# A change to a kernel

A Trainium2 kernel in Tile. Each change is traced through the code before it is run; then its result is given, and at the end why.

## The kernel

This version passes the check below. Parts that the changes do not touch are left out, as marked.

~~~python
import math
from contextlib import ExitStack
import concourse.bass as bass
import concourse.tile as tile
from concourse import mybir
from concourse._compat import with_exitstack
from concourse.masks import make_identity, make_upper_triangular
# ... lines 8 to 13 stand in the diff
PSUM = bass.MemoryType.PSUM
DRAM = bass.MemoryType.DRAM
P = 128
N, D, E = 3125, 96, 100000
NB = 25
NP = NB * P
EP, EC = 125, 800
GC = 8
GE = GC * P
NG = (E + NB * GE) // GE
NCH = NG * GC
HC = 4
REC = 8
SRC0 = 1600
AW = NP + 64
COLS = [(j * 512, min(512, NP - j * 512)) for j in range(7)]
KG = 5
FAR = 1 << 17
# ... lines 32 to 40 stand in the diff
    dram = ctx.enter_context(tc.tile_pool(name="dram", bufs=1, space=DRAM))
    small = ctx.enter_context(tc.tile_pool(name="small", bufs=2))
    A = dram.tile([NP, AW], F32, name="A")
    B = dram.tile([NP, NP], F32, name="B")
    recs = dram.tile([P * NCH, REC], F32, name="recs")
    Pt = dram.tile([NP, D], F32, name="Pt")
    Qt = dram.tile([NP, D], F32, name="Qt")
    Sd = dram.tile([NP, 2 * D], F32, name="Sd")
    ident = const.tile([P, P], F32, name="ident")
    make_identity(nc, ident)
    ones = const.tile([P, P], F32, name="ones")
    V.memset(ones, 1.0)
    lane = const.tile([P, P], F16, name="lane")
    G.iota(lane, pattern=[[1, P]], base=0, channel_multiplier=0, allow_small_or_imprecise_dtypes=True)
    part = const.tile([P, 1], F32, name="part")
    G.iota(part, pattern=[[0, 1]], base=0, channel_multiplier=1, allow_small_or_imprecise_dtypes=True)
    def load(name, shape, ap, dt=F32):
        t = const.tile(shape, dt, name=name)
        nc.sync.dma_start(t, ap)
        return t
    def column(name):
        return load("c_" + name, [D, 1], a[name].rearrange("(p o) -> p o", o=1))
    def spread(name, n=D):
        ap = a[name]
        return load("s_" + name, [P, n], bass.AP(tensor=ap.tensor, offset=ap.offset, ap=[[0, P], [1, n]]))
    def rsqrt(v, name, rows=P):
        n = v.shape[1]
        y = small.tile([P, n], F32, name=name, tag=f"rs_y{n}")[:rows]
        t = small.tile([P, n], F32, name=name + "_t", tag=f"rs_t{n}")[:rows]
        S.activation(t, v, AF.Sqrt)
        V.reciprocal(y, t)
        V.tensor_mul(t, y, y)
        V.tensor_mul(t, t, v)
        V.tensor_scalar(t, t, -0.5, 1.5, ALU.mult, ALU.add)
        V.tensor_mul(y, y, t)
        return y
    same = const.tile([P, NG], F32, name="same")
    row_out = const.tile([P, NG], I32, name="row_out")
    row_in = const.tile([P, NG], I32, name="row_in")
    W_edge = load("W_edge", [4, D], a["L2_gnn_W_edge"])
    b_edge = column("L2_gnn_b_edge")
    edge_mv = const.tile([D, 2], F32, name="edge_mv")
    with tc.tile_pool(name="sort", bufs=1) as sp, tc.tile_pool(name="sortw", bufs=2) as wp, \
            tc.tile_pool(name="sortp", bufs=1, space=PSUM) as pp, \
            tc.tile_pool(name="edgep", bufs=3, space=PSUM) as ep:
        di = sp.tile([EP, EC], I32, name="di")
        si = sp.tile([EP, EC], I32, name="si")
        ea = sp.tile([EP, EC * 4], F32, name="ea")
        nc.sync.dma_start(di, a["dst"].rearrange("(p c) -> p c", p=EP))
        nc.sync.dma_start(si, a["src"].rearrange("(p c) -> p c", p=EP))
        nc.sync.dma_start(ea, a["edge_attr_4"].rearrange("(p c) k -> p (c k)", p=EP))
        empty = sp.tile([P, NCH * REC], F32, name="empty")
        G.memset(empty, -1.0)
        nc.scalar.dma_start(recs.rearrange("(p s) k -> p (s k)", p=P), empty)
        tri = sp.tile([P, P], F32, name="tri")
        make_upper_triangular(nc, tri, val=1.0, diag=False)
        blk = sp.tile([EP, EC], F32, name="blk")
        ti = sp.tile([EP, EC], I32, name="ti")
        V.tensor_scalar(ti, di, 7, None, ALU.arith_shift_right)
        V.tensor_copy(blk, ti)
        rec = sp.tile([EP, EC, REC], F32, name="rec")
        V.tensor_copy(rec[:, :, 0:4], ea.rearrange("p (c k) -> p c k", k=4))
        V.tensor_scalar(rec[:, :, 4], si, -float(SRC0), None, ALU.add)
        ti2 = sp.tile([EP, EC], I32, name="ti2")
        V.tensor_scalar(ti2, di, 127, None, ALU.bitwise_and)
        V.tensor_copy(rec[:, :, 5], ti2)
        V.memset(rec[:, :, 6:8], 0.0)
        cnt = sp.tile([EP, NB], F32, name="cnt")
        slot = sp.tile([EP, EC], F32, name="slot")
        onesE = sp.tile([EP, EC], F32, name="onesE")
# ... lines 111 to 120 left out
        ptot = pp.tile([P, NB], F32, name="ptot")
        T.matmul(ptot, ones[:EP, :], cnt, start=True, stop=True)
        pbef = pp.tile([EP, NB], F32, name="pbef")
        T.matmul(pbef, tri[:EP, :EP], cnt, start=True, stop=True)
        ng = sp.tile([P, NB], F32, name="ng")
        ngi = sp.tile([P, NB], I32, name="ngi")
# ... lines 127 to 131 left out
        gb = sp.tile([P, NB + 1], F32, name="gb")
        V.memset(gb[:, 0:1], 0.0)
        V.tensor_tensor_scan(gb[:, 1:], ones[:, :NB], ng, 0.0, ALU.mult, ALU.add)
        off = sp.tile([EP, NB], F32, name="off")
# ... lines 136 to 140 left out
        slot_i = sp.tile([EP, EC], I32, name="slot_i")
        addr = sp.tile([EP, EC], I32, name="addr")
# ... lines 143 to 153 left out
        gi = sp.tile([P, NG + 1], F32, name="gi")
        G.iota(gi, pattern=[[1, NG + 1]], base=0, channel_multiplier=0, allow_small_or_imprecise_dtypes=True)
        gblk = sp.tile([P, NG + 1], F32, name="gblk")
# ... lines 157 to 161 left out
        gt = sp.tile([P, NG], F32, name="gt")
        gu = sp.tile([P, NG], F32, name="gu")
# ... lines 164 to 168 left out
        stats = sp.tile([D, 200, 6], F32, name="stats")
        for i in range(20):
            et = wp.tile([4, 5000], F32, name="et")
            nc.sync.dma_start(et, a["edge_attr_T"][:, i * 5000:(i + 1) * 5000])
            for j in range(10):
                ps = ep.tile([D, 500], F32, name="eps")
                T.matmul(ps, W_edge, et[:, j * 500:(j + 1) * 500], start=True, stop=True)
                r = wp.tile([D, 500], F32, name="er", bufs=3)
# ... lines 177 to 179 left out
    acc = None
    with tc.tile_pool(name="count", bufs=1) as cp, tc.tile_pool(name="onehot", bufs=12) as hp, \
            tc.tile_pool(name="acc", bufs=3) as ap_, tc.tile_pool(name="countp", bufs=8, space=PSUM) as pp:
        rec = cp.tile([P, NCH, REC], F32, name="rec")
        nc.sync.dma_start(rec.rearrange("p c k -> p (c k)"), recs.rearrange("(p c) k -> p (c k)", p=P))
        node = cp.tile([P, NP], F16, name="node")
        G.iota(node, pattern=[[1, NP]], base=-SRC0, channel_multiplier=0, allow_small_or_imprecise_dtypes=True)
        acc = cp.tile([P, AW], F32, name="acc0")
# ... lines 188 to 191 left out
                o = hp.tile([P, NP], F16, name="hs")
                V.tensor_scalar(o, node, rec[:, c, 4:5], None, ALU.is_equal)
                hs.append(o)
                o = hp.tile([P, P], F16, name="hd")
                V.tensor_scalar(o, lane, rec[:, c, 5:6], None, ALU.is_equal)
                hd.append(o)
            new = ap_.tile([P, AW], F32, name="acc")
            G.memset(new[:, NP:], 0.0)
            for j, (c0, w) in enumerate(COLS):
                ps = pp.tile([P, 512], F32, name="cps")[:, :w]
# ... lines 202 to 209 left out
    nodes = ctx.enter_context(tc.tile_pool(name="nodes", bufs=1))
    work = ctx.enter_context(tc.tile_pool(name="work", bufs=2))
    LAST = N - (NB - 1) * P
    x = nodes.tile([P, NB, D], F32, name="x")
    h = nodes.tile([P, NB, D], F32, name="h")
    big = nodes.tile([P, NB, D], F32, name="big")
# ... lines 216 to 218 left out
    def over_d(t, b0=0, nb=NB):
        return t[:, b0:b0 + nb, None].to_broadcast([P, nb, D])
    def over_b(t, nb=NB):
        return t[:, None, :].to_broadcast([P, nb, D])
    def layernorm_relu():
        m = small.tile([P, NB], F32, name="ln_m")
        v = small.tile([P, NB], F32, name="ln_v")
        V.tensor_reduce(m, x, AX.X, ALU.add)
        V.tensor_scalar(m, m, 1.0 / D, None, ALU.mult)
        V.tensor_sub(h, x, over_d(m))
        S.activation(big, h, AF.Square)
        V.tensor_reduce(v, big, AX.X, ALU.add)
        V.tensor_scalar(v, v, 1.0 / D, LN_EPS, ALU.mult, ALU.add)
        r = rsqrt(v, "ln_r")
        V.scalar_tensor_tensor(h, h, 0.0, over_d(r), ALU.max, ALU.mult)
    def transposed(pool, pp, src, name):
        t = pool.tile([D, NP], F32, name=name)
        for c0, w in COLS:
            ps = pp.tile([P, 512], F32, name="tps", tag="row")[:D, :w]
            for s in range(w // P):
                T.transpose(ps[:, s * P:(s + 1) * P], src[:, c0 // P + s, :], ident)
            S.activation(t[:, c0:c0 + w], ps, AF.Copy)
        return t
    def hop(table, stream, pp, lhs, consume, kept=None, look=None, loops=False):
        for j, (c0, w) in enumerate(COLS):
# ... lines 244 to 260 left out
    def load_piece(pool, table, j, kg, name="piece"):
        c0, w = COLS[j]
# ... lines 263 to 266 left out
    def rows_of(pp, zT, w, rhs):
        ps = pp.tile([P, 4, P], F32, name="rps", tag="row", bufs=2)[:, :w // P, :rhs.shape[1]]
        for s in range(w // P):
            T.matmul(ps[:, s, :], zT[:, s * P:(s + 1) * P], rhs, start=True, stop=True)
        return ps
    layernorm_relu()
    cnt_dst = nodes.tile([P, NB], F32, name="cnt_dst")
    cnt_src = nodes.tile([P, NB], F32, name="cnt_src")
    with tc.tile_pool(name="l0", bufs=1) as lp, tc.tile_pool(name="l0u", bufs=2) as up, \
            tc.tile_pool(name="l0s", bufs=4) as stream, tc.tile_pool(name="l0p", bufs=2, space=PSUM) as pp:
        dp = lp.tile([P, NB, len(COLS)], F32, name="dp")
        nc.sync.dma_start(dp, A[:, NP:NP + len(COLS)].rearrange("(b p) c -> p b c", p=P))
        V.tensor_reduce(cnt_dst, dp, AX.X, ALU.add)
        dc = lp.tile([P, NB], F32, name="dc")
        V.tensor_scalar(dc, cnt_dst, 1.0, None, ALU.max)
        V.tensor_copy(dc, rsqrt(dc, "rs_dc"))
        kept = {(0, kg): load_piece(lp, A, 0, kg, name=f"kept{kg}") for kg in range(NB // KG)}
        raw = lp.tile([P, NB, D + 1], F32, name="raw")
# ... lines 285 to 287 left out
        def first(j, c0, w, ps):
            zT = work.tile([P, 512], F32, name="zT")[:D + 1, :w]
            S.activation(zT, ps[0], AF.Copy)
            V.tensor_copy(raw[:, c0 // P:(c0 + w) // P, :], rows_of(pp, zT, w, ident[:D + 1, :D + 1]))
# ... lines 292 to 295 left out
                ps = pp.tile([P, 4, P], F32, name="btp", bufs=2)[:, :w // P, :]
# ... lines 297 to 305 left out
        dr = lp.tile([P, NB], F32, name="dr")
        sc = lp.tile([P, NB], F32, name="sc")
        V.tensor_scalar(dr, cnt_src, 1.0, None, ALU.max)
        V.tensor_scalar(dr, rsqrt(dr, "rs_dr"), BETA, None, ALU.mult)
        V.tensor_mul(sc, dr, dc)
        V.tensor_scalar(dr, dr, 1.0 / THETA, None, ALU.mult)
        hs = lp.tile([P, NB, D], F32, name="hs0")
# ... lines 313 to 317 left out
        for step in range(1, K_HOPS):
            last = step == K_HOPS - 1
            new = x if last else up.tile([P, NB, D + 1], F32, name="u")[:, :, :D]
            def onward(j, c0, w, ps):
                b0, nb = c0 // P, w // P
                zT = work.tile([P, 512], F32, name="zT")[:D, :w]
                S.activation(zT, ps[0], AF.Copy)
                t = work.tile([P, 4, D], F32, name="wt")[:, :nb, :]
                V.tensor_mul(t, rows_of(pp, zT, w, ident[:D, :D]), over_d(dr if last else sc, b0, nb))
                V.tensor_add(new[:, b0:b0 + nb, :], t, (x if last else hs)[:, b0:b0 + nb, :])
# ... lines 328 to 330 left out
    W1 = load("W_l1", [D, D], a["L1_gnn_W"])
    b1 = spread("L1_gnn_b")
    with tc.tile_pool(name="l1", bufs=1) as lp, tc.tile_pool(name="l1s", bufs=6) as stream, \
            tc.tile_pool(name="l1p", bufs=2, space=PSUM) as pp:
        hT = transposed(lp, pp, h, "hT")
        ex = lp.tile([P, NB, D], F32, name="ex")
        em = lp.tile([P, NB, D], F32, name="em")
# ... lines 338 to 340 left out
        def attend(j, c0, w, ps):
            b0, nb = c0 // P, w // P
            den = work.tile([P, 512], F32, name="den")[:D, :w]
            V.tensor_scalar(den, ps[1], 1e-30, None, ALU.max)
            V.reciprocal(den, den)
            zT = work.tile([P, 512], F32, name="zT")[:D, :w]
            V.tensor_mul(zT, ps[0], den)
            V.tensor_add(zT, zT, hT[:, c0:c0 + w])
            t = work.tile([P, 4, D], F32, name="wt")[:, :nb, :]
            V.tensor_add(t, rows_of(pp, zT, w, W1), over_b(b1, nb))
            V.tensor_add(x[:, b0:b0 + nb, :], x[:, b0:b0 + nb, :], t)
        hop(B, stream, pp, [em, ex], attend)
    layernorm_relu()
    Wn = load("W_node", [D, D], a["L2_gnn_W_node"])
    Wm = [load(f"W_msg{i}", [D, D], a["L2_gnn_W_msg"][i * D:(i + 1) * D]) for i in range(3)]
    bn_, gn, en = column("L2_gnn_b_node"), column("L2_gnn_g_node"), column("L2_gnn_beta_node")
    ge, ee = column("L2_gnn_g_edge"), column("L2_gnn_beta_edge")
    gm, bm = spread("L2_gnn_g_msg"), spread("L2_gnn_beta_msg")
    b_msg = load("b_msg", [1, D], a["L2_gnn_b_msg"].rearrange("(o d) -> o d", o=1))
    def affine(mv, g_, b_, name):
        v = const.tile([D, 1], F32, name=name + "_s")
        t = const.tile([D, 1], F32, name=name + "_t")
        V.tensor_scalar(t, mv[:, 1:2], BN_EPS, None, ALU.add)
        V.tensor_mul(v, rsqrt(t, name + "_r", D), g_)
        V.tensor_mul(t, v, mv[:, 0:1])
        V.tensor_sub(t, b_, t)
        return v, t
    cb = nodes.tile([P, D], F32, name="cb")
    with tc.tile_pool(name="l2", bufs=1) as lp, tc.tile_pool(name="l2p", bufs=2, space=PSUM) as pp:
        hT = transposed(lp, pp, h, "hT")
        rT = lp.tile([D, NP], F32, name="rT")
        stats = lp.tile([D, len(COLS), 6], F32, name="nstats")
        for j, (c0, w) in enumerate(COLS):
            ps = pp.tile([P, 512], F32, name="nps", tag="hop0")[:D, :w]
# ... lines 375 to 377 left out
        mv = lp.tile([D, 2], F32, name="nmv")
        V.bn_aggr(mv, stats.rearrange("p a b -> p (a b)"))
        s_, t_ = affine(mv, gn, en, "nbn")
        V.tensor_scalar(rT, rT, s_, t_, ALU.mult, ALU.add)
        for c0, w in COLS:
# ... lines 383 to 385 left out
        s_, t_ = affine(edge_mv, ge, ee, "ebn")
        W3 = const.tile([D, D], F32, name="W3")
# ... lines 388 to 415 left out
    with tc.tile_pool(name="msg", bufs=1) as lp, tc.tile_pool(name="gath", bufs=4) as gp, \
# ... lines 417 to 424 left out
        for g in range(NG):
# ... lines 426 to 429 left out
            for half in range(GC // HC):
# ... lines 431 to 453 left out
                for c in range(HC):
                    cs = slice(c * P, (c + 1) * P)
                    T.matmul(ps[:, c, :], ef[:, cs], W3, start=True, stop=False)
                    T.matmul(ps[:, c, :], ohT[:, cs], qg, start=False, stop=True)
                t = wp.tile([P, HC, D], F32, name="mt")
                V.tensor_add(t, ps, pg)
                dd = wp.tile([P, HC, 2 * D], F32, name="dd")
                V.scalar_tensor_tensor(dd[:, :, :D], t, 0.0, over_b(cb, HC), ALU.max, ALU.subtract)
                S.activation(dd[:, :, D:], dd[:, :, :D], AF.Square)
                for c in range(HC):
                    T.matmul(seg, oh[:, c, :], dd[:, c, :], start=half == 0 and c == 0,
                             stop=half == GC // HC - 1 and c == HC - 1)
            new = wp.tile([P, 2 * D], F32, name="sacc")
            V.scalar_tensor_tensor(new, acc, same[:, g:g + 1], seg, ALU.mult, ALU.add)
            G.indirect_dma_start(
                out=Sd, out_offset=bass.IndirectOffsetOnAxis(ap=row_out[:, g:g + 1], axis=0),
                in_=new, in_offset=None, bounds_check=NP - 1, oob_is_err=False)
            acc = new
    with tc.tile_pool(name="agg", bufs=1) as lp, tc.tile_pool(name="aggp", bufs=2, space=PSUM) as pp:
        sd = lp.tile([P, NB, 2 * D], F32, name="sd")
        nc.sync.dma_start(sd, Sd.rearrange("(b p) d -> p b d", p=P))
        ps = pp.tile([P, 2 * D], F32, name="tot")
        for b in range(NB):
            T.matmul(ps, ones, sd[:, b, :], start=b == 0, stop=b == NB - 1)
        mean = lp.tile([P, 2 * D], F32, name="mean")
        V.tensor_scalar(mean, ps, 1.0 / E, None, ALU.mult)
        v = lp.tile([P, D], F32, name="mvar")
        V.tensor_mul(v, mean[:, :D], mean[:, :D])
        V.tensor_sub(v, mean[:, D:], v)
        V.tensor_scalar(v, v, 0.0, BN_EPS, ALU.max, ALU.add)
        gr = lp.tile([P, D], F32, name="gr")
        V.tensor_mul(gr, rsqrt(v, "rs_msg"), gm)
        sh = lp.tile([P, D], F32, name="sh")
        V.tensor_mul(sh, gr, mean[:, :D])
        V.tensor_sub(sh, bm, sh)
        V.tensor_mul(sd[:, :, :D], sd[:, :, :D], over_b(gr))
        V.tensor_add(x, x, sd[:, :, :D])
        V.tensor_mul(big, over_b(sh), over_d(cnt_dst))
        V.tensor_add(x, x, big)
    layernorm_relu()
    Wg = [load("W_g1", [D, D], a["L3_gnn_W1"]), load("W_g2", [D, D], a["L3_gnn_W2"])]
    bg = [spread("L3_gnn_b1"), spread("L3_gnn_b2")]
    a1 = spread("L3_gnn_a1", 1)
    with tc.tile_pool(name="l3", bufs=1) as lp, tc.tile_pool(name="l3s", bufs=6) as stream, \
            tc.tile_pool(name="l3p", bufs=2, space=PSUM) as pp:
        dv = lp.tile([P, NB], F32, name="dv")
        V.tensor_scalar(dv, cnt_dst, 1.0, None, ALU.add)
        V.tensor_copy(dv, rsqrt(dv, "rs_dv"))
        u = lp.tile([P, NB, D], F32, name="u3")
        u2 = lp.tile([P, NB, D], F32, name="u4")
        V.tensor_mul(u, h, over_d(dv))
        for layer in range(2):
            def conv(j, c0, w, ps):
                b0, nb = c0 // P, w // P
                zT = work.tile([P, 512], F32, name="zT")[:D, :w]
                S.activation(zT, ps[0], AF.Copy)
                t = work.tile([P, 4, D], F32, name="wt")[:, :nb, :]
                V.tensor_mul(t, rows_of(pp, zT, w, Wg[layer]), over_d(dv, b0, nb))
                V.tensor_add(t, t, over_b(bg[layer], nb))
                if layer == 0:
                    n = work.tile([P, 4, D], F32, name="wn")[:, :nb, :]
                    V.tensor_scalar(n, t, 0.0, a1, ALU.min, ALU.mult)
                    V.scalar_tensor_tensor(t, t, 0.0, n, ALU.max, ALU.add)
                    V.tensor_mul(u2[:, b0:b0 + nb, :], t, over_d(dv, b0, nb))
                    return
                V.tensor_add(t, t, x[:, b0:b0 + nb, :])
                if c0 + w <= N:
                    nc.scalar.dma_start(out[c0:c0 + w].rearrange("(b p) d -> p b d", p=P), t)
# ... lines 522 to 527 stand in the diff
    from concourse.bass_utils import run_bass_kernel_spmd
    nc = bacc.Bacc("TRN2", target_bir_lowering=False, num_devices=1)
    given = {name: np.ascontiguousarray(v) for name, v in inputs.items()}
    given["edge_attr_T"] = np.ascontiguousarray(given["edge_attr_4"].T)
    arrays, args = {}, {}
    for name, v in given.items():
        arrays[f"in_{name}"] = v
        args[name] = nc.dram_tensor(f"in_{name}", v.shape, mybir.dt.from_np(v.dtype), kind="ExternalInput").ap()
    out = nc.dram_tensor("out_0", (N, D), F32, kind="ExternalOutput").ap()
    with tile.TileContext(nc) as tc:
        gnn_kernel(tc, args, out)
    return run_bass_kernel_spmd(nc, [arrays], core_ids=[0]).results[0]["out_0"]
~~~

## The check

Each version is built for the chip and then run in the instruction-level simulator with its race detector on. The run must end, and the outputs must be finite and agree with the reference within bounds. A version can fail by a data race, a semaphore race, a deadlock, NaN or inf, wrong values, a read of memory that it has not written, or a refusal by the build. The simulator fills memory that was never written with NaN and refuses most reads of bytes that still belong to an earlier tile. Tile gives a tile its slot at its first write; tiles of one tag take their slots in the order in which the code first writes them, while other ready work may be reordered; a deadlock over slots is found when the kernel is built. The race detector takes semaphore waits and drains, with what follows from them, as order. Queue order serves between TensorE's matmuls and transposes, except in the row-tile case below; on another engine it does not order a compute instruction's write after an earlier compute instruction's read, whatever the distance. It also counts as data races, when nothing orders them, two engines on one PSUM bank and 32-partition quadrant, reads included; two matmuls from different row tiles of one tiling mode into one bank and quadrant; and two Pool instructions in which different Q7 cores both read or both write the same 16 partitions, the cores being counted from each operand's start partition. A wait on an engine's compute instruction covers its earlier compute instructions. Most reads of SBUF or PSUM bytes last written under another tensor's name are refused, padding included.

## Change 1, to the kernel above

~~~diff
--- before.py
+++ after.py
@@ -8,6 +8,8 @@
 F32 = mybir.dt.float32
 F16 = mybir.dt.float16
 I32 = mybir.dt.int32
+F8 = mybir.dt.float8e4
+U8 = mybir.dt.uint8
 AF = mybir.ActivationFunctionType
 ALU = mybir.AluOpType
 AX = mybir.AxisListType
@@ -32,9 +34,561 @@
 LN_EPS = 1e-5
 BN_EPS = 1e-5
 K_HOPS, ALPHA, BETA = 10, 0.1, 0.9
+TOP = 15
+EX0, EM0 = 1.2, 0.33
+U0 = 64.0
 THETA = BETA ** K_HOPS + ALPHA * sum(BETA ** i for i in range(K_HOPS))
 @with_exitstack
-def gnn_kernel(ctx: ExitStack, tc: tile.TileContext, a: dict, out: bass.AP):
+def narrow(ctx: ExitStack, tc: tile.TileContext, a: dict, out: bass.AP, flag: bass.AP):
+    nc = tc.nc
+    V, S, G, T = nc.vector, nc.scalar, nc.gpsimd, nc.tensor
+    const = ctx.enter_context(tc.tile_pool(name="const", bufs=1))
+    dram = ctx.enter_context(tc.tile_pool(name="dram", bufs=1, space=DRAM))
+    small = ctx.enter_context(tc.tile_pool(name="small", bufs=2))
+    A = dram.tile([NP, NP], U8, name="A")
+    deg = dram.tile([NP, 8], F32, name="deg")
+    recs = dram.tile([P * NCH, REC], F32, name="recs")
+    Pt = dram.tile([NP, D], F32, name="Pt")
+    Qt = dram.tile([NP, D], F32, name="Qt")
+    Sd = dram.tile([NP, 2 * D], F32, name="Sd")
+    ident = const.tile([P, P], F32, name="ident")
+    make_identity(nc, ident)
+    ones = const.tile([P, P], F32, name="ones")
+    V.memset(ones, 1.0)
+    lane = const.tile([P, P], F16, name="lane")
+    G.iota(lane, pattern=[[1, P]], base=0, channel_multiplier=0, allow_small_or_imprecise_dtypes=True)
+    ident8 = const.tile([P, P], F8, name="ident8")
+    V.tensor_copy(ident8, ident, saturate=False)
+    top = const.tile([P, 1], F32, name="top")
+    V.memset(top, -float(TOP))
+    over = const.tile([P, NG], F32, name="over")
+    part = const.tile([P, 1], F32, name="part")
+    G.iota(part, pattern=[[0, 1]], base=0, channel_multiplier=1, allow_small_or_imprecise_dtypes=True)
+    where = [const]
+    def load(name, shape, ap, dt=F32):
+        t = where[-1].tile(shape, dt, name=name)
+        nc.sync.dma_start(t, ap)
+        return t
+    def column(name):
+        return load("c_" + name, [D, 1], a[name].rearrange("(p o) -> p o", o=1))
+    def spread(name, n=D):
+        ap = a[name]
+        return load("s_" + name, [P, n], bass.AP(tensor=ap.tensor, offset=ap.offset, ap=[[0, P], [1, n]]))
+    def rsqrt(v, name, rows=P):
+        n = v.shape[1]
+        y = small.tile([P, n], F32, name=name, tag=f"rs_y{n}")[:rows]
+        t = small.tile([P, n], F32, name=name + "_t", tag=f"rs_t{n}")[:rows]
+        S.activation(t, v, AF.Sqrt)
+        V.reciprocal(y, t)
+        V.tensor_mul(t, y, y)
+        V.tensor_mul(t, t, v)
+        V.tensor_scalar(t, t, -0.5, 1.5, ALU.mult, ALU.add)
+        V.tensor_mul(y, y, t)
+        return y
+    same = const.tile([P, NG], F32, name="same")
+    row_out = const.tile([P, NG], I32, name="row_out")
+    row_in = const.tile([P, NG], I32, name="row_in")
+    W_edge = load("W_edge", [4, D], a["L2_gnn_W_edge"])
+    b_edge = column("L2_gnn_b_edge")
+    edge_mv = const.tile([D, 2], F32, name="edge_mv")
+    with tc.tile_pool(name="sort", bufs=1) as sp, tc.tile_pool(name="sortw", bufs=2) as wp, \
+            tc.tile_pool(name="sortp", bufs=1, space=PSUM) as pp, \
+            tc.tile_pool(name="edgep", bufs=3, space=PSUM) as ep:
+        di = sp.tile([EP, EC], I32, name="di")
+        si = sp.tile([EP, EC], I32, name="si")
+        ea = sp.tile([EP, EC * 4], F32, name="ea")
+        nc.sync.dma_start(di, a["dst"].rearrange("(p c) -> p c", p=EP))
+        nc.sync.dma_start(si, a["src"].rearrange("(p c) -> p c", p=EP))
+        nc.sync.dma_start(ea, a["edge_attr_4"].rearrange("(p c) k -> p (c k)", p=EP))
+        empty = sp.tile([P, NCH * REC], F32, name="empty")
+        G.memset(empty, -1.0)
+        nc.scalar.dma_start(recs.rearrange("(p s) k -> p (s k)", p=P), empty)
+        tri = sp.tile([P, P], F32, name="tri")
+        make_upper_triangular(nc, tri, val=1.0, diag=False)
+        blk = sp.tile([EP, EC], F32, name="blk")
+        ti = sp.tile([EP, EC], I32, name="ti")
+        V.tensor_scalar(ti, di, 7, None, ALU.arith_shift_right)
+        V.tensor_copy(blk, ti)
+        rec = sp.tile([EP, EC, REC], F32, name="rec")
+        V.tensor_copy(rec[:, :, 0:4], ea.rearrange("p (c k) -> p c k", k=4))
+        V.tensor_scalar(rec[:, :, 4], si, -float(SRC0), None, ALU.add)
+        ti2 = sp.tile([EP, EC], I32, name="ti2")
+        V.tensor_scalar(ti2, di, 127, None, ALU.bitwise_and)
+        V.tensor_copy(rec[:, :, 5], ti2)
+        V.memset(rec[:, :, 6:8], 0.0)
+        cnt = sp.tile([EP, NB], F32, name="cnt")
+        slot = sp.tile([EP, EC], F32, name="slot")
+        onesE = sp.tile([EP, EC], F32, name="onesE")
+        V.memset(onesE, 1.0)
+        V.memset(slot, -1.0)
+        for b in range(NB):
+            m = wp.tile([EP, EC], F32, name="m")
+            c = wp.tile([EP, EC], F32, name="c")
+            V.tensor_scalar(m, blk, float(b), None, ALU.is_equal)
+            V.tensor_tensor_scan(c, onesE, m, 0.0, ALU.mult, ALU.add)
+            V.tensor_copy(cnt[:, b:b + 1], c[:, EC - 1:EC])
+            V.tensor_mul(c, c, m)
+            V.tensor_add(slot, slot, c)
+        ptot = pp.tile([P, NB], F32, name="ptot")
+        T.matmul(ptot, ones[:EP, :], cnt, start=True, stop=True)
+        pbef = pp.tile([EP, NB], F32, name="pbef")
+        T.matmul(pbef, tri[:EP, :EP], cnt, start=True, stop=True)
+        ng = sp.tile([P, NB], F32, name="ng")
+        ngi = sp.tile([P, NB], I32, name="ngi")
+        V.tensor_scalar(ng, ptot, float(GE - 1), None, ALU.add)
+        V.tensor_copy(ngi, ng)
+        V.tensor_scalar(ngi, ngi, GE.bit_length() - 1, None, ALU.arith_shift_right)
+        V.tensor_copy(ng, ngi)
+        V.tensor_scalar(ng, ng, 1.0, None, ALU.max)
+        gb = sp.tile([P, NB + 1], F32, name="gb")
+        V.memset(gb[:, 0:1], 0.0)
+        V.tensor_tensor_scan(gb[:, 1:], ones[:, :NB], ng, 0.0, ALU.mult, ALU.add)
+        off = sp.tile([EP, NB], F32, name="off")
+        V.scalar_tensor_tensor(off, gb[:EP, :NB], float(GE), pbef, ALU.mult, ALU.add)
+        for b in range(NB):
+            m = wp.tile([EP, EC], F32, name="m")
+            V.tensor_scalar(m, blk, float(b), off[:, b:b + 1], ALU.is_equal, ALU.mult)
+            V.tensor_add(slot, slot, m)
+        slot_i = sp.tile([EP, EC], I32, name="slot_i")
+        addr = sp.tile([EP, EC], I32, name="addr")
+        V.tensor_copy(slot_i, slot)
+        V.tensor_scalar(ti, slot_i, 127, None, ALU.bitwise_and)
+        V.tensor_scalar(ti2, slot_i, 7, None, ALU.arith_shift_right)
+        V.scalar_tensor_tensor(addr, ti, float(NCH), ti2, ALU.mult, ALU.add)
+        for c in range(EC):
+            ins = G.indirect_dma_start(
+                out=recs, out_offset=bass.IndirectOffsetOnAxis(ap=addr[:, c:c + 1], axis=0),
+                in_=rec[:, c, :], in_offset=None)
+            if c:
+                tc.declare_no_dep(ins.ins, group="recs", reason="each edge has a row of its own")
+            tc.add_to_no_dep_group("recs", ins.ins)
+        gi = sp.tile([P, NG + 1], F32, name="gi")
+        G.iota(gi, pattern=[[1, NG + 1]], base=0, channel_multiplier=0, allow_small_or_imprecise_dtypes=True)
+        gblk = sp.tile([P, NG + 1], F32, name="gblk")
+        V.memset(gblk, -1.0)
+        for b in range(NB + 1):
+            V.scalar_tensor_tensor(gblk, gi, gb[:, b:b + 1], gblk, ALU.is_ge, ALU.add)
+        V.memset(same[:, 0:1], 0.0)
+        V.tensor_tensor(same[:, 1:], gblk[:, 1:NG], gblk[:, :NG - 1], ALU.is_equal)
+        gt = sp.tile([P, NG], F32, name="gt")
+        gu = sp.tile([P, NG], F32, name="gu")
+        V.tensor_scalar(gt, gblk[:, :NG], float(P), part, ALU.mult, ALU.add)
+        V.tensor_tensor(gu, gblk[:, :NG], gblk[:, 1:], ALU.is_equal)
+        V.scalar_tensor_tensor(row_out, gu, float(FAR), gt, ALU.mult, ALU.add)
+        V.tensor_scalar(gu, gblk[:, :NG], float(NB - 1), float(P), ALU.min, ALU.mult)
+        V.tensor_scalar(row_in, gu, part, None, ALU.add)
+        stats = sp.tile([D, 200, 6], F32, name="stats")
+        for i in range(20):
+            et = wp.tile([4, 5000], F32, name="et")
+            nc.sync.dma_start(et, a["edge_attr_T"][:, i * 5000:(i + 1) * 5000])
+            for j in range(10):
+                ps = ep.tile([D, 500], F32, name="eps")
+                T.matmul(ps, W_edge, et[:, j * 500:(j + 1) * 500], start=True, stop=True)
+                r = wp.tile([D, 500], F32, name="er", bufs=3)
+                S.activation(r, ps, AF.Relu, bias=b_edge)
+                V.bn_stats(stats[:, i * 10 + j, :], r)
+        V.bn_aggr(edge_mv, stats.rearrange("p a b -> p (a b)"))
+    with tc.tile_pool(name="count", bufs=1) as cp, tc.tile_pool(name="onehot", bufs=12) as hp, \
+            tc.tile_pool(name="acc", bufs=3) as ap_, tc.tile_pool(name="countp", bufs=8, space=PSUM) as pp:
+        rec = cp.tile([P, NCH, REC], F32, name="rec")
+        nc.sync.dma_start(rec.rearrange("p c k -> p (c k)"), recs.rearrange("(p c) k -> p (c k)", p=P))
+        node = cp.tile([P, NP], F16, name="node")
+        G.iota(node, pattern=[[1, NP]], base=-SRC0, channel_multiplier=0, allow_small_or_imprecise_dtypes=True)
+        acc = cp.tile([P, NP], F32, name="acc0")
+        V.memset(acc, 0.0)
+        for g in range(NG):
+            hs, hd = [], []
+            for c in range(g * GC, g * GC + GC):
+                o = hp.tile([P, NP], F16, name="hs")
+                V.tensor_scalar(o, node, rec[:, c, 4:5], None, ALU.is_equal)
+                hs.append(o)
+                o = hp.tile([P, P], F16, name="hd")
+                V.tensor_scalar(o, lane, rec[:, c, 5:6], None, ALU.is_equal)
+                hd.append(o)
+            new = ap_.tile([P, NP], F32, name="acc")
+            sums = ap_.tile([P, 8], F32, name="sums")
+            G.memset(sums, 0.0)
+            for j, (c0, w) in enumerate(COLS):
+                ps = pp.tile([P, 512], F32, name="cps")[:, :w]
+                for i in range(GC):
+                    T.matmul(ps, hd[i], hs[i][:, c0:c0 + w], start=i == 0, stop=i == GC - 1)
+                V.scalar_tensor_tensor(new[:, c0:c0 + w], acc[:, c0:c0 + w], same[:, g:g + 1], ps,
+                                       ALU.mult, ALU.add, accum_out=sums[:, j:j + 1])
+            new8 = ap_.tile([P, NP], F8, name="new8")
+            S.activation(new8, new, AF.Copy, saturate=True)
+            junk = cp.tile([P, NP], F16, name="junk")
+            S.activation(junk, new, AF.Relu, bias=top, accum_out=over[:, g:g + 1])
+            G.indirect_dma_start(
+                out=A, out_offset=bass.IndirectOffsetOnAxis(ap=row_out[:, g:g + 1], axis=0),
+                in_=new8.bitcast(U8), in_offset=None, bounds_check=NP - 1, oob_is_err=False)
+            G.indirect_dma_start(
+                out=deg, out_offset=bass.IndirectOffsetOnAxis(ap=row_out[:, g:g + 1], axis=0),
+                in_=sums, in_offset=None, bounds_check=NP - 1, oob_is_err=False)
+            acc = new
+    some = small.tile([P, 1], F32, name="some")
+    V.tensor_reduce(some, over, AX.X, ALU.add)
+    with tc.tile_pool(name="flagp", bufs=1, space=PSUM) as pp:
+        ps = pp.tile([P, 1], F32, name="fps")
+        T.matmul(ps, ones, some, start=True, stop=True)
+        V.tensor_scalar(flag, ps, 0.5, None, ALU.is_gt)
+    nodes = ctx.enter_context(tc.tile_pool(name="nodes", bufs=1))
+    work = ctx.enter_context(tc.tile_pool(name="work", bufs=2))
+    LAST = N - (NB - 1) * P
+    x = nodes.tile([P, NB, D], F32, name="x")
+    h = nodes.tile([P, NB, D], F32, name="h")
+    cnt_dst = nodes.tile([P, NB], F32, name="cnt_dst")
+    cnt_src = nodes.tile([P, NB], F32, name="cnt_src")
+    B8 = nodes.tile([P, NB, NP], F8, name="B8")
+    def load_x():
+        V.memset(x[:, NB - 1, :], 0.0)
+        nc.scalar.dma_start(x[:, :NB - 1, :], a["x"][:(NB - 1) * P].rearrange("(b p) d -> p b d", p=P))
+        nc.scalar.dma_start(x[:LAST, NB - 1, :], a["x"][(NB - 1) * P:])
+    load_x()
+    def over_d(t, b0=0, nb=NB):
+        return t[:, b0:b0 + nb, None].to_broadcast([P, nb, D])
+    def over_b(t, nb=NB):
+        return t[:, None, :].to_broadcast([P, nb, D])
+    def layernorm_relu(big):
+        m = small.tile([P, NB], F32, name="ln_m")
+        v = small.tile([P, NB], F32, name="ln_v")
+        V.tensor_reduce(m, x, AX.X, ALU.add)
+        V.tensor_scalar(m, m, 1.0 / D, None, ALU.mult)
+        V.tensor_sub(h, x, over_d(m))
+        S.activation(big, h, AF.Square)
+        V.tensor_reduce(v, big, AX.X, ALU.add)
+        V.tensor_scalar(v, v, 1.0 / D, LN_EPS, ALU.mult, ALU.add)
+        r = rsqrt(v, "ln_r")
+        V.scalar_tensor_tensor(h, h, 0.0, over_d(r), ALU.max, ALU.mult)
+    def split(hi, lo, t):
+        S.activation(hi, t, AF.Copy)
+        V.tensor_sub(lo, t, hi)
+    def transposed(pool, pp, src, name):
+        t = pool.tile([D, NP], F32, name=name)
+        for c0, w in COLS:
+            ps = pp.tile([P, 512], F32, name="tps", tag="row")[:D, :w]
+            for s in range(w // P):
+                T.transpose(ps[:, s * P:(s + 1) * P], src[:, c0 // P + s, :], ident)
+            S.activation(t[:, c0:c0 + w], ps, AF.Copy)
+        return t
+    def gather(pp, table, u, consume, each=2, between=None):
+        m = u.shape[2]
+        for b0 in range(0, NB, each):
+            n = min(each, NB - b0)
+            ps = pp.tile([P, each, 512 // each], F32, name="hop")[:, :n, :m]
+            for i in range(n):
+                for k in range(NB):
+                    T.matmul(ps[:, i, :], table[:, k, (b0 + i) * P:(b0 + i + 1) * P], u[:, k, :],
+                             start=k == 0, stop=k == NB - 1)
+            consume(b0, n, ps)
+            if between:
+                between(b0, n)
+    def rows_of(pp, zT, w, rhs):
+        ps = pp.tile([P, 4, P], F32, name="rps", tag="row", bufs=2)[:, :w // P, :rhs.shape[1]]
+        for s in range(w // P):
+            T.matmul(ps[:, s, :], zT[:, s * P:(s + 1) * P], rhs, start=True, stop=True)
+        return ps
+    with tc.tile_pool(name="l0", bufs=1) as lp, tc.tile_pool(name="l0u", bufs=2) as up, \
+            tc.tile_pool(name="l0p", bufs=3, space=PSUM) as pp, tc.tile_pool(name="l0t", bufs=2, space=PSUM) as tp:
+        A8 = lp.tile([P, NB, NP], F8, name="A8")
+        for j in range(5):
+            cs = slice(j * 640, (j + 1) * 640)
+            for q, eng in enumerate((nc.sync, nc.scalar)):
+                ks = slice(q * 13, min(NB, q * 13 + 13))
+                eng.dma_start(A8[:, ks, cs].bitcast(U8),
+                              A[ks.start * P:ks.stop * P, cs].rearrange("(k p) c -> p k c", p=P))
+        layernorm_relu(up.tile([P, NB, D], F32, name="big", tag="u"))
+        dp = small.tile([P, NB, 8], F32, name="dp", bufs=1)
+        nc.sync.dma_start(dp, deg.rearrange("(b p) c -> p b c", p=P))
+        V.tensor_reduce(cnt_dst, dp[:, :, :len(COLS)], AX.X, ALU.add)
+        dc = lp.tile([P, NB], F32, name="dc")
+        V.tensor_scalar(dc, cnt_dst, 1.0, None, ALU.max)
+        V.tensor_copy(dc, rsqrt(dc, "rs_dc"))
+        V.tensor_scalar(dc, dc, U0, None, ALU.mult)
+        back = lp.tile([P, NB], F32, name="back")
+        V.reciprocal(back, dc)
+        V.tensor_scalar(back, back, 1.0 / THETA, None, ALU.mult)
+        V.tensor_mul(h, h, over_d(dc))
+        u = up.tile([P, NB, 2 * D + 2], F16, name="u")
+        split(u[:, :, :D], u[:, :, D:2 * D], h)
+        V.memset(u[:, :, 2 * D:], 1.0)
+        hs, raw = h, x
+        V.tensor_scalar(hs, h, ALPHA, None, ALU.mult)
+        def first(b0, n, ps):
+            t = work.tile([P, 2, D], F32, name="wt")[:, :n, :]
+            S.activation(t, ps[:, :, D:2 * D], AF.Copy)
+            V.tensor_add(raw[:, b0:b0 + n, :], ps[:, :, :D], t)
+            V.tensor_copy(cnt_src[:, b0:b0 + n], ps[:, :, 2 * D])
+        def turn(k, b0):
+            n = min(4, NB - b0)
+            ps = tp.tile([P, 4, P], F32, name="btp")[:, :n, :]
+            for i in range(n):
+                T.matmul(ps[:, i, :], A8[:, k, (b0 + i) * P:(b0 + i + 1) * P], ident8, start=True, stop=True)
+            o = B8[:, b0:b0 + n, k * P:(k + 1) * P]
+            if (k + b0 // 4) % 2:
+                S.activation(o, ps, AF.Copy, saturate=False)
+            else:
+                V.tensor_copy(o, ps, saturate=False)
+        turns = [(k, b0) for k in range(NB) for b0 in range(0, NB, 4)]
+        gather(pp, A8, u, first)
+        dr = lp.tile([P, NB], F32, name="dr")
+        sc = lp.tile([P, NB], F32, name="sc")
+        V.tensor_scalar(dr, cnt_src, 1.0, None, ALU.max)
+        V.tensor_scalar(dr, rsqrt(dr, "rs_dr"), BETA / U0, None, ALU.mult)
+        V.tensor_mul(sc, dr, dc)
+        V.tensor_scalar(dr, dr, 1.0 / THETA, None, ALU.mult)
+        u = up.tile([P, NB, 2 * D + 2], F16, name="u")[:, :, :2 * D]
+        V.tensor_mul(raw, raw, over_d(sc))
+        V.tensor_add(raw, raw, hs)
+        split(u[:, :, :D], u[:, :, D:], raw)
+        load_x()
+        for b in range(NB):
+            V.scalar_tensor_tensor(x[:, b, :], hs[:, b, :], back[:, b:b + 1], x[:, b, :], ALU.mult, ALU.add)
+        for step in range(1, K_HOPS):
+            last = step == K_HOPS - 1
+            new = None if last else up.tile([P, NB, 2 * D + 2], F16, name="u")[:, :, :2 * D]
+            def onward(b0, n, ps):
+                by, base = (dr, x) if last else (sc, hs)
+                for i in range(n):
+                    b = b0 + i
+                    t = work.tile([P, D], F32, name="wt1")
+                    V.scalar_tensor_tensor(t, ps[:, i, :D], by[:, b:b + 1], base[:, b, :], ALU.mult, ALU.add)
+                    o = x[:, b, :] if last else work.tile([P, D], F32, name="wt2")
+                    V.scalar_tensor_tensor(o, ps[:, i, D:], by[:, b:b + 1], t, ALU.mult, ALU.add)
+                    if not last:
+                        split(new[:, b, :D], new[:, b, D:], o)
+            def some_turns(b0, n):
+                for _ in range(2 if step <= K_HOPS - 2 else 99):
+                    if turns:
+                        turn(*turns.pop(0))
+            gather(pp, A8, u, onward, between=some_turns)
+            u = new
+    where.append(ctx.enter_context(tc.tile_pool(name="late", bufs=1)))
+    W1 = load("W_l1", [D, D], a["L1_gnn_W"])
+    b1 = spread("L1_gnn_b")
+    with tc.tile_pool(name="l1", bufs=1) as lp, tc.tile_pool(name="l1w", bufs=3) as wp, \
+            tc.tile_pool(name="l1p", bufs=3, space=PSUM) as pp, tc.tile_pool(name="l1q", bufs=2, space=PSUM) as qp:
+        ex = lp.tile([P, NB, D], F32, name="ex")
+        layernorm_relu(ex)
+        em = lp.tile([P, NB, D], F32, name="em")
+        u = lp.tile([P, NB, 4 * D], F16, name="u1")
+        shift = lp.tile([P, 1], F32, name="shift")
+        V.memset(shift, EX0)
+        S.activation(ex, h, AF.Exp, bias=shift)
+        V.scalar_tensor_tensor(em, h, EM0, ex, ALU.mult, ALU.mult)
+        split(u[:, :, :D], u[:, :, D:2 * D], ex)
+        split(u[:, :, 2 * D:3 * D], u[:, :, 3 * D:], em)
+        eps = lp.tile([P, NB], F32, name="eps")
+        V.tensor_scalar(eps, cnt_dst, 0.5, 1e-7, ALU.is_gt, ALU.mult)
+        def attend(b, n, ps):
+            lo = wp.tile([P, 2, D], F32, name="lo")
+            q = ps[:, 0, :].rearrange("p (a b d) -> p a b d", a=2, b=2)
+            S.activation(lo, q[:, :, 1, :], AF.Copy)
+            t = wp.tile([P, 2, D], F32, name="both")
+            V.tensor_add(t, q[:, :, 0, :], lo)
+            den = wp.tile([P, D], F32, name="den")
+            V.tensor_scalar(den, t[:, 0, :], EM0, 1e-30, ALU.mult, ALU.max)
+            V.reciprocal(den, den)
+            z = wp.tile([P, D], F32, name="z")
+            V.tensor_mul(z, t[:, 1, :], den)
+            V.scalar_tensor_tensor(z, z, eps[:, b:b + 1], h[:, b, :], ALU.add, ALU.add)
+            zp = qp.tile([P, P], F32, name="zp")[:D, :]
+            T.transpose(zp, z, ident)
+            zT = wp.tile([D, P], F32, name="zT")
+            S.activation(zT, zp, AF.Copy)
+            op = qp.tile([P, D], F32, name="op")
+            T.matmul(op, zT, W1, start=True, stop=True)
+            V.tensor_add(x[:, b, :], x[:, b, :], op)
+        V.tensor_add(x, x, over_b(b1))
+        gather(pp, B8, u, attend, each=1)
+    Wn = load("W_node", [D, D], a["L2_gnn_W_node"])
+    Wm = [load(f"W_msg{i}", [D, D], a["L2_gnn_W_msg"][i * D:(i + 1) * D]) for i in range(3)]
+    bn_, gn, en = column("L2_gnn_b_node"), column("L2_gnn_g_node"), column("L2_gnn_beta_node")
+    ge, ee = column("L2_gnn_g_edge"), column("L2_gnn_beta_edge")
+    gm, bm = spread("L2_gnn_g_msg"), spread("L2_gnn_beta_msg")
+    b_msg = load("b_msg", [1, D], a["L2_gnn_b_msg"].rearrange("(o d) -> o d", o=1))
+    def affine(mv, g_, b_, name):
+        v = where[-1].tile([D, 1], F32, name=name + "_s")
+        t = where[-1].tile([D, 1], F32, name=name + "_t")
+        V.tensor_scalar(t, mv[:, 1:2], BN_EPS, None, ALU.add)
+        V.tensor_mul(v, rsqrt(t, name + "_r", D), g_)
+        V.tensor_mul(t, v, mv[:, 0:1])
+        V.tensor_sub(t, b_, t)
+        return v, t
+    cb = nodes.tile([P, D], F32, name="cb")
+    with tc.tile_pool(name="l2", bufs=1) as lp, tc.tile_pool(name="l2p", bufs=2, space=PSUM) as pp:
+        rT = lp.tile([D, NP], F32, name="rT")
+        layernorm_relu(lp.tile([P, NB, D], F32, name="Ps"))
+        hT = transposed(lp, pp, h, "hT")
+        stats = lp.tile([D, len(COLS), 6], F32, name="nstats")
+        for j, (c0, w) in enumerate(COLS):
+            ps = pp.tile([P, 512], F32, name="nps", tag="hop0")[:D, :w]
+            T.matmul(ps, Wn, hT[:, c0:c0 + w], start=True, stop=True)
+            S.activation(rT[:, c0:c0 + w], ps, AF.Relu, bias=bn_)
+            V.bn_stats(stats[:, j, :], rT[:, c0:min(c0 + w, N)])
+        mv = lp.tile([D, 2], F32, name="nmv")
+        V.bn_aggr(mv, stats.rearrange("p a b -> p (a b)"))
+        s_, t_ = affine(mv, gn, en, "nbn")
+        V.tensor_scalar(rT, rT, s_, t_, ALU.mult, ALU.add)
+        for c0, w in COLS:
+            b0, nb = c0 // P, w // P
+            V.tensor_add(x[:, b0:b0 + nb, :], x[:, b0:b0 + nb, :],
+                         rows_of(pp, rT[:, c0:c0 + w], w, ident[:D, :D]))
+        s_, t_ = affine(edge_mv, ge, ee, "ebn")
+        W3 = where[-1].tile([D, D], F32, name="W3")
+        V.tensor_scalar(W3, Wm[2], s_, None, ALU.mult)
+        ps = pp.tile([P, 512], F32, name="nps", tag="hop0")[:1, :D]
+        T.matmul(ps, t_, Wm[2], start=True, stop=True)
+        V.tensor_add(b_msg, b_msg, ps)
+        Ps = lp.tile([P, NB, D], F32, name="Ps2")
+        Qs = lp.tile([P, NB, D], F32, name="Qs")
+        for b in range(NB):
+            ps = pp.tile([P, 2, D], F32, name="pqps", tag="hop1")
+            hb = hT[:, b * P:(b + 1) * P]
+            T.matmul(ps[:, 0, :], hb, Wm[0], start=True, stop=True)
+            T.matmul(ps[:, 1, :], hb, Wm[1], start=True, stop=False)
+            T.matmul(ps[:, 1, :], ones[0:1, :], b_msg, start=False, stop=True)
+            S.activation(Ps[:, b, :], ps[:, 0, :], AF.Copy)
+            V.tensor_copy(Qs[:, b, :], ps[:, 1, :])
+        nc.sync.dma_start(Pt.rearrange("(b p) d -> p b d", p=P), Ps)
+        nc.sync.dma_start(Qt.rearrange("(b p) d -> p b d", p=P), Qs)
+        ps = pp.tile([P, 512], F32, name="nps", tag="hop0")[:1, :D]
+        me = lp.tile([D, 1], F32, name="me")
+        V.tensor_scalar(me, edge_mv[:, 0:1], float(E), None, ALU.mult)
+        T.matmul(ps, me, W3, start=True, stop=False)
+        for b in range(NB):
+            T.matmul(ps, cnt_src[:, b:b + 1], Ps[:, b, :], start=False, stop=False)
+            T.matmul(ps, cnt_dst[:, b:b + 1], Qs[:, b, :], start=False, stop=b == NB - 1)
+        cr = lp.tile([1, D], F32, name="cr")
+        S.activation(cr, ps, AF.Relu, scale=1.0 / E)
+        ps = pp.tile([P, 512], F32, name="nps", tag="hop0")[:, :D]
+        T.matmul(ps, ones[0:1, :], cr, start=True, stop=True)
+        V.tensor_copy(cb, ps)
+    with tc.tile_pool(name="msg", bufs=1) as lp, tc.tile_pool(name="gath", bufs=4) as gp, \
+            tc.tile_pool(name="msgw", bufs=3) as wp, \
+            tc.tile_pool(name="msgp", bufs=1, space=PSUM) as p1, tc.tile_pool(name="msgq", bufs=2, space=PSUM) as p2:
+        rec = lp.tile([P, NCH, REC], F32, name="rec2")
+        nc.sync.dma_start(rec.rearrange("p c k -> p (c k)"), recs.rearrange("(p c) k -> p (c k)", p=P))
+        srow = lp.tile([P, NCH], I32, name="srow")
+        V.tensor_scalar(srow, rec[:, :, 4], float(SRC0), None, ALU.add)
+        acc = lp.tile([P, 2 * D], F32, name="sacc0")
+        V.memset(acc, 0.0)
+        for g in range(NG):
+            qg = gp.tile([P, D], F32, name="qg")
+            G.indirect_dma_start(out=qg, out_offset=None, in_=Qt,
+                                 in_offset=bass.IndirectOffsetOnAxis(ap=row_in[:, g:g + 1], axis=0))
+            seg = p2.tile([P, 2 * D], F32, name="seg")
+            for half in range(GC // HC):
+                k0 = g * GC + half * HC
+                pg = gp.tile([P, HC, D], F32, name="pg")
+                for c in range(HC):
+                    G.indirect_dma_start(out=pg[:, c, :], out_offset=None, in_=Pt,
+                                         in_offset=bass.IndirectOffsetOnAxis(ap=srow[:, k0 + c:k0 + c + 1], axis=0))
+                ps = p1.tile([4, HC * P], F32, name="eT")
+                for c in range(HC):
+                    T.matmul(ps[:, c * P:(c + 1) * P], rec[:, k0 + c, 0:4], ident, start=True, stop=True)
+                eT = wp.tile([4, HC * P], F32, name="eTs")
+                V.tensor_copy(eT, ps)
+                ps = p1.tile([D, HC * P], F32, name="ef")
+                T.matmul(ps, W_edge, eT, start=True, stop=True)
+                ef = wp.tile([D, HC * P], F32, name="efs")
+                S.activation(ef, ps, AF.Relu, bias=b_edge)
+                oh = wp.tile([P, HC, P], F32, name="oh")
+                V.tensor_tensor(oh, lane[:, None, :].to_broadcast([P, HC, P]),
+                                rec[:, k0:k0 + HC, 5:6].to_broadcast([P, HC, P]), ALU.is_equal)
+                ps = p1.tile([P, HC * P], F32, name="ohT")
+                for c in range(HC):
+                    T.transpose(ps[:, c * P:(c + 1) * P], oh[:, c, :], ident)
+                ohT = wp.tile([P, HC * P], F32, name="ohTs")
+                S.activation(ohT, ps, AF.Copy)
+                ps = p2.tile([P, HC, D], F32, name="pre")
+                for c in range(HC):
+                    cs = slice(c * P, (c + 1) * P)
+                    T.matmul(ps[:, c, :], ef[:, cs], W3, start=True, stop=False)
+                    T.matmul(ps[:, c, :], ohT[:, cs], qg, start=False, stop=True)
+                t = wp.tile([P, HC, D], F32, name="mt")
+                V.tensor_add(t, ps, pg)
+                dd = wp.tile([P, HC, 2 * D], F32, name="dd")
+                V.scalar_tensor_tensor(dd[:, :, :D], t, 0.0, over_b(cb, HC), ALU.max, ALU.subtract)
+                S.activation(dd[:, :, D:], dd[:, :, :D], AF.Square)
+                for c in range(HC):
+                    T.matmul(seg, oh[:, c, :], dd[:, c, :], start=half == 0 and c == 0,
+                             stop=half == GC // HC - 1 and c == HC - 1)
+            new = wp.tile([P, 2 * D], F32, name="sacc")
+            V.scalar_tensor_tensor(new, acc, same[:, g:g + 1], seg, ALU.mult, ALU.add)
+            G.indirect_dma_start(
+                out=Sd, out_offset=bass.IndirectOffsetOnAxis(ap=row_out[:, g:g + 1], axis=0),
+                in_=new, in_offset=None, bounds_check=NP - 1, oob_is_err=False)
+            acc = new
+    with tc.tile_pool(name="agg", bufs=1) as lp, tc.tile_pool(name="aggp", bufs=2, space=PSUM) as pp:
+        sd = lp.tile([P, NB, 2 * D], F32, name="sd")
+        nc.sync.dma_start(sd, Sd.rearrange("(b p) d -> p b d", p=P))
+        ps = pp.tile([P, 2 * D], F32, name="tot")
+        for b in range(NB):
+            T.matmul(ps, ones, sd[:, b, :], start=b == 0, stop=b == NB - 1)
+        mean = lp.tile([P, 2 * D], F32, name="mean")
+        V.tensor_scalar(mean, ps, 1.0 / E, None, ALU.mult)
+        v = lp.tile([P, D], F32, name="mvar")
+        V.tensor_mul(v, mean[:, :D], mean[:, :D])
+        V.tensor_sub(v, mean[:, D:], v)
+        V.tensor_scalar(v, v, 0.0, BN_EPS, ALU.max, ALU.add)
+        gr = lp.tile([P, D], F32, name="gr")
+        V.tensor_mul(gr, rsqrt(v, "rs_msg"), gm)
+        sh = lp.tile([P, D], F32, name="sh")
+        V.tensor_mul(sh, gr, mean[:, :D])
+        V.tensor_sub(sh, bm, sh)
+        V.tensor_mul(sd[:, :, :D], sd[:, :, :D], over_b(gr))
+        V.tensor_add(x, x, sd[:, :, :D])
+        V.tensor_mul(sd[:, :, D:], over_b(sh), over_d(cnt_dst))
+        V.tensor_add(x, x, sd[:, :, D:])
+    Wg = [load("W_g1", [D, D], a["L3_gnn_W1"]), load("W_g2", [D, D], a["L3_gnn_W2"])]
+    bg = [spread("L3_gnn_b1"), spread("L3_gnn_b2")]
+    a1 = spread("L3_gnn_a1", 1)
+    with tc.tile_pool(name="l3", bufs=1) as lp, tc.tile_pool(name="l3w", bufs=3) as wp, \
+            tc.tile_pool(name="l3p", bufs=3, space=PSUM) as pp, tc.tile_pool(name="l3q", bufs=2, space=PSUM) as qp:
+        dv = lp.tile([P, NB], F32, name="dv")
+        dvu = lp.tile([P, NB], F32, name="dvu")
+        V.tensor_scalar(dv, cnt_dst, 1.0, None, ALU.add)
+        V.tensor_copy(dv, rsqrt(dv, "rs_dv"))
+        us = [lp.tile([P, NB, D], F32, name=f"us{i}") for i in range(2)]
+        u = [lp.tile([P, NB, 2 * D], F16, name=f"u3{i}") for i in range(2)]
+        layernorm_relu(us[1])
+        V.tensor_add(x, x, over_b(bg[1]))
+        def weigh(i, b, t):
+            zp = qp.tile([P, P], F32, name="zp")[:D, :]
+            T.transpose(zp, t, ident)
+            zT = wp.tile([D, P], F32, name="zT")
+            S.activation(zT, zp, AF.Copy)
+            op = qp.tile([P, D], F32, name="op")
+            T.matmul(op, zT, Wg[i], start=True, stop=True)
+            V.tensor_scalar(us[i][:, b, :], op, dv[:, b:b + 1], None, ALU.mult)
+            split(u[i][:, b, :D], u[i][:, b, D:], us[i][:, b, :])
+        def conv(i, b, ps, base):
+            t = wp.tile([P, D], F32, name="cs")
+            V.tensor_add(t, ps[:, :D], us[i][:, b, :])
+            V.tensor_add(t, t, ps[:, D:])
+            o = wp.tile([P, D], F32, name="co")
+            V.scalar_tensor_tensor(o, t, dv[:, b:b + 1], base, ALU.mult, ALU.add)
+            return o
+        def conv1(b0, n, ps):
+            for i in range(n):
+                b = b0 + i
+                t = conv(0, b, ps[:, i, :], bg[0])
+                m = wp.tile([P, D], F32, name="wn")
+                V.tensor_scalar(m, t, 0.0, a1, ALU.min, ALU.mult)
+                V.scalar_tensor_tensor(t, t, 0.0, m, ALU.max, ALU.add)
+                weigh(1, b, t)
+        def conv2(b0, n, ps):
+            for i in range(n):
+                b = b0 + i
+                t = conv(1, b, ps[:, i, :], x[:, b, :])
+                w = P if b < NB - 1 else LAST
+                nc.sync.dma_start(out[b * P:b * P + w], t[:w])
+        for b in range(NB):
+            weigh(0, b, h[:, b, :])
+        gather(pp, B8, u[0], conv1)
+        gather(pp, B8, u[1], conv2)
+@with_exitstack
+def wide(ctx: ExitStack, tc: tile.TileContext, a: dict, out: bass.AP):
     nc = tc.nc
     V, S, G, T = nc.vector, nc.scalar, nc.gpsimd, nc.tensor
     const = ctx.enter_context(tc.tile_pool(name="const", bufs=1))
@@ -522,6 +1076,14 @@
                 else:
                     nc.scalar.dma_start(out[c0:N], t[:N - c0, 0, :])
             hop(B, stream, pp, [u, u2][layer:layer + 1], conv, loops=True)
+@with_exitstack
+def gnn_kernel(ctx: ExitStack, tc: tile.TileContext, a: dict, out: bass.AP):
+    keep = ctx.enter_context(tc.tile_pool(name="keep", bufs=1))
+    flag = keep.tile([P, 1], I32, name="flag")
+    narrow(tc, a, out, flag)
+    too_high = tc.nc.values_load(flag[0:1, 0:1], min_val=0, max_val=1)
+    with tc.If(too_high > 0):
+        wide(tc, a, out)
 def kernel(**inputs):
     import numpy as np
     import concourse.bacc as bacc
~~~

### Trace

**Step 1, the hunks.**
- Hunk 1 adds dtype names `F8`, `U8`.
- Hunk 2 adds `TOP`, `EX0`, `EM0`, `U0` and a whole kernel `narrow`. It has DRAM `A` as U8 [3200, 3200], `deg`, an fp8 `A8` and `B8` in SBUF, F16 high/low pairs `u`, `gather` on tag `hop`, transposing `turn`s, and reordered weights in l3. It writes `flag`. The old kernel becomes `wide`.
- Hunk 3 adds a `gnn_kernel` that runs `narrow`, loads `flag` into registers and runs `wide` under `tc.If(too_high > 0)`.

**Step 2, count loop.** NG = 125600 // 1024 = 122 and NCH = 976. Does every byte of `A` and `deg` get written? `ng` is at least 1 per block, so each of the 25 blocks ends in a group with `row_out` in bounds. Earlier groups carry `FAR` and are dropped. `sums` is [P, 8]: the memset fills column 7 and `accum_out` fills 0 to 6, while `dp[:, :, :len(COLS)]` reads 7 columns. At the last group of a block the sums are those of the whole accumulated row, hence the degree.

Empty slots hold -1 in column 5; `lane` starts at 0, so `hd` is zero there. Tag `acc` has three slots: at g = 0 `new` takes one, at g = 1 the previous one is read, so two are live. `junk`, one slot, only has to drain.

**Step 3, fp8 exactness and the flag.** Counts up to 15 need 4 significant bits, which fp8e4 holds. `over` receives the sum of relu(new - 15) for all 122 columns, each written by its own ACTIVATE; `top` is memset first. The matmul with `ones` sums over partitions and `flag` becomes 0 or 1 in all 128 rows. For a random graph of 100000 edges over 3125² pairs it is 0.

**Step 4, space at l0, in bytes per partition, padded to 32.**
- `const`: 512+512+256+128+32+512+32+3·512+384+32+32 = 3968. `keep`: 32.
- `small`: two slots of (128+128+32+32+384+384+128+128+32) = 2752, plus `dp` 800, gives 3552.
- `nodes`: 9600·2+128·2+80000+384 = 99840.
- `work`: 2·(768+384+384) = 3072.
- `l0`: 80000+4·128 = 80512. `l0u`: 2·9728 = 19456.

The total is 210432. The Trainium skill's SBUF page gives about 208 KiB, 212992, so 2560 bytes remain. Later loads go to `late`, opened after l0 closes. The count phase: 31232+6400+12800+6400, 3·(12800+32+3200) and 12·6656, about 185 KB plus 7.5 KB. It fits.

**Step 5, PSUM banks.** Count: 8. `flagp`: 1. l0: 3 + 2. l1: 3 + 2·2 = 7. l2: `row`, `hop0`, `hop1` at 2 each = 6. msg: 3 + 4 = 7. l3: 7. In `gather` with each=2, the regions start at columns 0 and 256, m is at most 194. Does the second group's `start` hurt the first? It clears bits, not data, and group 0 has issued its k = 24 matmul before it. The closed sum stays.

**Step 6, l0 buffers.** Tag `u`: `big` takes slot 1, the first `u` slot 2, the second slot 1 after the variance reduce. In step 1 `new` needs slot 2, whose last reader is the first gather, already complete before `cnt_src` feeds `dr`. Step 8 behaves the same; step 9 allocates none. Views of `2 * D` columns are fully written by `split`, and the first `u` has its last two columns set by memset. `A8` loads: blocks 0–12 and 13–24, columns 5·640 = 3200. No gap.

**Step 7, l0 arithmetic.** `dc` = 64·rs(deg), `u` = h·dc, `hs` = α·h·dc. `sc` = (β/64)·rs_r·dc, so raw·sc + hs keeps the scale of 64. At the last hop, `dr` has 1/θ and 1/64, and `hs`·`back` = α·h/θ is added to the reloaded x. `load_x` follows the read of `raw`, which is x, by `split`; Tile orders the write after it. `back` is taken from `dc` before anything alters it. The values agree with the passing form of `sc` and `dr`.

**Step 8, turns.** There are 25·7 = 175. Steps 1 to 8 offer 8·13·2 = 208 calls, so the list empties. For (k=0, b0=0), `A8[:, 0, 0:512]` goes to `B8[:, 0:4, 0:128]`; the last, (24, 24), has n = 1. out[src, dst] = A[dst, src], so `B8` is the transpose and complete. The fp8 writes go to SBUF, so the 4-byte PSUM write rule does not apply.

**Step 9, l1.** `u` holds ex_hi, ex_lo, em_hi, em_lo, and `q` with a=2, b=2 picks these. Num / (EM0·den) removes 0.33 and e^1.2 cancels. Isolated nodes give 0·1e30 = 0 and `eps` 0. Can F16 overflow? `em` = 0.33·h·e^(h+1.2) passes 65504 only near h = 8.8, while a normalised row of 96 usually peaks well below that. It stays finite on ordinary data. Each VectorE op has one PSUM input, since the low half is copied by ScalarE first.

**Step 10, l2, msg, agg.** `big` is now a spare tile `Ps`, and `sd[:, :, D:]` replaces it in agg after the `tot` matmuls have read it. `cnt_dst`, `cnt_src` are written in l0.

**Step 11, l3.** `weigh` gives (h·W)·dv, and `conv` adds the neighbours and `us` itself, then multiplies by dv and adds bias: linear, same result as before. `us[1]` is scratch for the norm, then overwritten by `weigh(1, ...)`. The last output block writes `t[:53]`, rows 3072 to 3124.

**Step 12, the branch.** `values_load` reads `flag` after its one writer. `wide` opens its pools after those of `narrow` have closed, with 32 bytes of `keep` below. Group "recs" is shared, but c = 0 in `wide` keeps its dependencies and the DRAM tiles are other ones. The Trainium skill does not say whether fp8 stationary with F16 moving is allowed; neither is fp32, and both are one element per cell.

**Step 13, weighing.** No fault was found. What remains open is acceptance by the builder: the `saturate` argument, mixed fp8/F16 matmuls, and 2560 bytes of room. The riskiest access is the gather from `B8` in l1, closed by `for _ in range(2 if step <= K_HOPS - 2 else 99)` with 175 turns done. The forecast is a pass, with a build refusal as the main alternative.

Verdict before the run: it passes the check (chance of passing: 77 in 100).

### Result

The version passed the check. It also gave the right result on a Trainium2 chip.

## Why change 1 passed

A near version was refused by the build:

~~~text
ValueError: Not enough space for pool "l0u" with 19 kb per partition, max_allocated=0 in MemoryType.SB. There was 6.53125 kb per partition left
  Pool allocated at kernel.py:287
  line 1092, in kernel: gnn_kernel(tc, args, out)
~~~

From that version to this one (the hunks that bear on the fault; one other is left out):

~~~diff
--- before.py
+++ after.py
@@ -65,6 +65,7 @@
     part = const.tile([P, 1], F32, name="part")
     G.iota(part, pattern=[[0, 1]], base=0, channel_multiplier=1, allow_small_or_imprecise_dtypes=True)
+    where = [const]
     def load(name, shape, ap, dt=F32):
-        t = const.tile(shape, dt, name=name)
+        t = where[-1].tile(shape, dt, name=name)
         nc.sync.dma_start(t, ap)
         return t
@@ -239,7 +240,9 @@
     cnt_src = nodes.tile([P, NB], F32, name="cnt_src")
     B8 = nodes.tile([P, NB, NP], F8, name="B8")
-    V.memset(x[:, NB - 1, :], 0.0)
-    nc.scalar.dma_start(x[:, :NB - 1, :], a["x"][:(NB - 1) * P].rearrange("(b p) d -> p b d", p=P))
-    nc.scalar.dma_start(x[:LAST, NB - 1, :], a["x"][(NB - 1) * P:])
+    def load_x():
+        V.memset(x[:, NB - 1, :], 0.0)
+        nc.scalar.dma_start(x[:, :NB - 1, :], a["x"][:(NB - 1) * P].rearrange("(b p) d -> p b d", p=P))
+        nc.scalar.dma_start(x[:LAST, NB - 1, :], a["x"][(NB - 1) * P:])
+    load_x()
     def over_d(t, b0=0, nb=NB):
         return t[:, b0:b0 + nb, None].to_broadcast([P, nb, D])
@@ -302,12 +305,13 @@
         V.tensor_copy(dc, rsqrt(dc, "rs_dc"))
         V.tensor_scalar(dc, dc, U0, None, ALU.mult)
-        V.scalar_tensor_tensor(x, h, ALPHA / THETA, x, ALU.mult, ALU.add)
+        back = lp.tile([P, NB], F32, name="back")
+        V.reciprocal(back, dc)
+        V.tensor_scalar(back, back, 1.0 / THETA, None, ALU.mult)
         V.tensor_mul(h, h, over_d(dc))
         u = up.tile([P, NB, 2 * D + 2], F16, name="u")
         split(u[:, :, :D], u[:, :, D:2 * D], h)
         V.memset(u[:, :, 2 * D:], 1.0)
-        hs = lp.tile([P, NB, D], F32, name="hs0")
+        hs, raw = h, x
         V.tensor_scalar(hs, h, ALPHA, None, ALU.mult)
-        raw = h
         def first(b0, n, ps):
             t = work.tile([P, 2, D], F32, name="wt")[:, :n, :]
@@ -337,4 +341,7 @@
         V.tensor_add(raw, raw, hs)
         split(u[:, :, :D], u[:, :, D:], raw)
+        load_x()
+        for b in range(NB):
+            V.scalar_tensor_tensor(x[:, b, :], hs[:, b, :], back[:, b:b + 1], x[:, b, :], ALU.mult, ALU.add)
         for step in range(1, K_HOPS):
             last = step == K_HOPS - 1
@@ -356,4 +363,5 @@
             gather(pp, A8, u, onward, between=some_turns)
             u = new
+    where.append(ctx.enter_context(tc.tile_pool(name="late", bufs=1)))
     W1 = load("W_l1", [D, D], a["L1_gnn_W"])
     b1 = spread("L1_gnn_b")
@@ -400,6 +408,6 @@
     b_msg = load("b_msg", [1, D], a["L2_gnn_b_msg"].rearrange("(o d) -> o d", o=1))
     def affine(mv, g_, b_, name):
-        v = const.tile([D, 1], F32, name=name + "_s")
-        t = const.tile([D, 1], F32, name=name + "_t")
+        v = where[-1].tile([D, 1], F32, name=name + "_s")
+        t = where[-1].tile([D, 1], F32, name=name + "_t")
         V.tensor_scalar(t, mv[:, 1:2], BN_EPS, None, ALU.add)
         V.tensor_mul(v, rsqrt(t, name + "_r", D), g_)
@@ -427,5 +435,5 @@
                          rows_of(pp, rT[:, c0:c0 + w], w, ident[:D, :D]))
         s_, t_ = affine(edge_mv, ge, ee, "ebn")
-        W3 = const.tile([D, D], F32, name="W3")
+        W3 = where[-1].tile([D, D], F32, name="W3")
         V.tensor_scalar(W3, Wm[2], s_, None, ALU.mult)
         ps = pp.tile([P, 512], F32, name="nps", tag="hop0")[:1, :D]
~~~

The tightest place is SBUF while l0 is open. `A8` and `B8` take 80000 bytes per partition each. Padded, the pools open before `l0u` come to 190976 bytes, and `l0u` needs 2 · 9728 = 19456, in all 210432. The Trainium skill's SBUF page leaves about 208 KiB.

The near version failed exactly there: `l0u` wanted 19 kb and 6.53125 kb (6688 bytes) was left. Two differences account for it. It kept `hs = lp.tile([P, NB, D], F32, name="hs0")`, 9600 bytes, and it placed the later weights, the `affine` results and `W3` in `const`, 5696 bytes that l0 had to carry. Here `where.append(...)` opens `late` after l0 closes, and `hs, raw = h, x` reuses live tiles. Either saving alone is too small: the near version was short by 12768 bytes.

The reuse needs care, since `raw` overwrites x. `load_x()` stands after `split(u[:, :, :D], u[:, :, D:], raw)`, and Tile orders that reload behind the reads. `back` is 1/(dc·THETA), so `hs[:, b, :]` times it restores the ALPHA·h/THETA that the old line added before h was scaled.

The trace in hindsight. The forecast was right, and step 4 decided it with step 7. Recounted: 210432 bytes at l0, 184800 in the count phase plus the 7.5 KB of step 4, 175 turns against 208 calls, last block 53 rows. The near message implies about 160 bytes less usable space than step 4's 212992, so likely 2400 rather than 2560 remain; the cause is not shown. The pass settles the doubts of step 13: the `saturate` argument, fp8 with F16 matmuls, and space. Step 12 on "recs" in `wide` rested on left-out lines, and step 3's zero flag on a guess about the graph; whether the branch was ever taken is not shown.

To carry over. When a change adds large resident tables, sum every pool open at the tightest phase, including tiles of long-lived pools first written much later. Where live tiles are then reused to fit, check that the reload follows the last read and that any scaling is undone.
